# A change to a kernel

A Trainium2 kernel in raw Bass. Each change is traced through the code before it is run; then its result is given, and at the end why.

## The inputs

From the reference program:

~~~python
kernel_name = 'mk_xattn_ffn_d1_seqx_r2_b52df1'
~~~

The reference program's inputs, by name, type and shape:

~~~text
x: float32 [2, 1024, 2048]
pos_BxS: int32 [2, 1024]
ctx_1024: float32 [2, 2048, 512]
L0_xattn_attn_read_w: float32 [512, 3, 4]
L0_xattn_attn_read_g: float32 [1536]
L0_xattn_attn_read_b: float32 [1536]
L0_xattn_qkv_w: float32 [3, 512, 512]
L0_xattn_attn_wod_w: float32 [520, 512]
L0_xattn_attn_wab_w: float32 [112, 512]
L0_xattn_attn_wab_b: float32 [112]
L0_xattn_attn_du_w: float32 [512, 8]
L0_xattn_attn_du_b: float32 [512]
L0_xattn_mlp_read_w: float32 [512, 2, 4]
L0_xattn_mlp_read_g: float32 [1024]
L0_xattn_mlp_read_b: float32 [1024]
L0_xattn_mlp_wod_w: float32 [520, 2048]
L0_xattn_mlp_wab_w: float32 [112, 2048]
L0_xattn_mlp_wab_b: float32 [112]
L0_xattn_mlp_du_w: float32 [512, 8]
L0_xattn_mlp_du_b: float32 [512]
L0_ffn_A: float32 [8, 16, 2048]
L0_ffn_B: float32 [8, 2048, 16]
L0_ffn_Wr: float32 [8, 2048]
L0_ffn_br: float32 [8]
~~~

## The kernel

This version passes the check below. Parts that the changes do not touch are left out, as marked.

~~~python
from contextlib import ExitStack
import numpy as np
import concourse.bass as bass
from concourse import mybir
F32 = mybir.dt.float32
F32R = mybir.dt.float32r
BF16 = mybir.dt.bfloat16
I32 = mybir.dt.int32
ALU = mybir.AluOpType
ACT = mybir.ActivationFunctionType
AX_X = mybir.AxisListType.X
P = 128
B, L, D = 2, 1024, 2048
H, C = 512, 4
NH = 16
HD = H // NH
HALF = HD // 2
# ... lines 18 to 24 left out
T = B * L
NT = T // P
TPB = L // P
BLK = 512
TB = BLK // P
NBLK = T // BLK
# ... lines 31 to 34 left out
HCH = H // P
# ... lines 36 to 40 left out
RD1, RD2 = 3, 2
# ... lines 42 to 157 left out
    def wait_ge(self, sem, value):
        if value > self.met.get(sem.name, 0):
            self.met[sem.name] = value
            self.e.wait_ge(sem, value)
class Steps:
    def __init__(self, sem):
        self.sem, self.n = sem, 0
    def then_inc(self, instruction):
        self.n += 1
        instruction.then_inc(self.sem, 1)
        return self.n
class Ring:
    def __init__(self, banks, emptied, counts=None):
        self.banks, self.sems, self.turn, self.table = banks, emptied, 0, {}
# ... lines 172 to 180 left out
    def sem(self, key):
        return self.sems[self.table[key][0]]
    def before(self, key):
        return self.table[key][1]
    def emptied(self, key):
        return self.table[key][1] + self.table[key][2]
def program(nc, x, xT, pos, inv_freq, ident_in, causal_in, spread_in,
# ... lines 188 to 190 left out
    with ExitStack() as ctx:
        def sem(name):
            return ctx.enter_context(nc.semaphore(name))
        def sems(name, n):
            return [sem(f"{name}{k}") for k in range(n)]
        ps = ctx.enter_context(nc.psum_tensor("ps", [P, 8, 512], F32))
        def dram(name, shape, dt=F32):
            return nc.dram_tensor(name, shape, dt, kind="Internal").ap()
        rope_d = dram("rope_tables", [2, HALF, T])
        qk_d = dram("qk_split", [B, 2, NH, 2, 2, HALF, L])
# ... lines 201 to 205 left out
        v_d = dram("values", [B, P, TPB, H])
        base = (nc.sbuf_base + 31) // 32 * 32
        top = nc.sbuf_usable_end
        place = [base]
        def sb(name, shape, dt=F32):
            size = int(np.prod(shape[1:])) * (2 if dt == BF16 else 4)
            size = (size + 31) // 32 * 32
            assert place[0] + size <= top, (name, place[0] + size - top)
            t = nc.alloc_sbuf_tensor_at(name, shape, dt, offset=place[0])
            place[0] += size
            return t
        def move(dst, src):
            dst, src = (a.bitcast(F32) if a.dtype == F32R else a for a in (dst, src))
            return nc.sync.dma_start(dst, src)
        V, S, G = nc.vector, nc.scalar, nc.gpsimd
        pe, act, dve, pool, sp = (Engine(e) for e in (nc.tensor, nc.scalar, nc.vector, nc.gpsimd, nc.sync))
        dve_own, act_own, pool_own = (Steps(sem(n)) for n in ("dve_own", "act_own", "pool_own"))
        ident = sb("ident", [P, P])
        mhalf = sb("mhalf", [P, 4])
        rstd1 = sb("rstd1", [P, NT])
# ... lines 226 to 248 stand in the diff
        p_my = sb("p_ymoments", [P, 2, RD1, 2])
        p_sc = sb("p_yscale", [P, 2, 4, RD1])
# ... lines 251 to 268 stand in the diff
        rinv = sb("a_rowinv", [P, 4 * TB])
        rb = sb("a_rowinv_wide", [P, 4 * TB, HD])
        rT = sb("a_rowinv_T", [P, BLK])
        a_oT = [sb(f"a_oT{i}", [P, BLK]) for i in range(2)]
        a_pT = [sb(f"a_pT{i}", [P, 4 * TB * BLK]) for i in range(PTR)]
        w_raw = [sb(f"a_w_raw{i}", [P, HCH * P]) for i in range(2)]
        w_two = [sb(f"a_w_two{i}", [P, 2, HCH * P], F32R) for i in range(2)]
        attend_end = place[0]
        NW = 5
        win, w2, w2s = [], [], []
        for k in range(NW):
            start = place[0]
            win.append(sb(f"m_win{k}", [P, 2, HCH, P], F32R))
            end, place[0] = place[0], start
# ... lines 283 to 309 left out
        place[0] = start
# ... lines 311 to 313 left out
        place[0] = keep
# ... lines 315 to 341 left out
        hT_end, place[0] = place[0], hT_place
        hT_lo = sb("m_hT_lo", [P, MCH, BLK], F32R)
        place[0] = hT_end
        assert place[0] <= attend_end, place[0] - attend_end
        f_oT = [oTt[:, :, :]]
        for k, start, end in ((2, yhi_place, hT_place), (3, hT_place, attend_end)):
# ... lines 348 to 355 left out
            g1.append(sb(f"m_first_gate{k}", [P, 4, NA]))
            dlT.append(sb(f"m_first_lowT{k}", [P, P]))
            assert place[0] <= end
        place[0] = y2_place
        hs += [sb(f"m_last_hs{k}", [P, D]) for k in range(2)]
        assert place[0] <= y2_end
        place[0] = yhi_place
        m_x.append(sb("m_last_x", [P, D]))
        ident_loaded = sem("ident_loaded")
        memsets_done, tables_ready = sem("memsets_done"), sem("tables_ready")
        MHALF, ONES1, ZEROS = 1, 2, 2
        READ1, WSUM, WQ, MASKS, READ2, ASUM = 3, 4, 5, 7, 8, 9
        sums_mm = sem("sums_mm")
        emptied = sems("bank_emptied", 8)
# ... lines 370 to 376 stand in the diff
        var1_ready, rstd1_ready, read1_mm, z_ready = (
            sem(n) for n in ("var1_ready", "rstd1_ready", "read1_mm", "z_ready"))
        yvar1_ready, yrstd1_ready, yscale1_ready, y1_ready, turn1_mm = (
            sem(n) for n in ("yvar1_ready", "yrstd1_ready", "yscale1_ready", "y1_ready", "turn1_mm"))
        angles_ready, sines_ready, rope_stored = (
# ... lines 382 to 388 stand in the diff
        inv_ready, wide_ready, wide_turned, o_ready = (
            sem(n) for n in ("inv_ready", "wide_ready", "wide_turned", "o_ready"))
        oT_stored = sems("oT_stored", 2)
        raw_loaded, two_stored, two_ready = sems("raw_loaded", 4), sems("two_stored", 3), sem("two_ready")
        const2_loaded, rep2_loaded = (sem(n) for n in ("const2_loaded", "rep2_loaded"))
        oT_loaded, hs_loaded, mx_loaded = sems("oT_loaded", 4), sems("hs_loaded", 6), sems("mx_loaded", 2)
        hs_stored, out_stored = sems("hs_stored", 4), sems("out_stored", 6)
# ... lines 396 to 400 left out
        quarter_used = sems("quarter_used", 2)
# ... lines 402 to 405 left out
        wt_loaded = sems("wt_loaded", NW)
        mlp_mm, wod2_mm = sem("mlp_mm"), sem("wod2_mm")
        hhi_ready, hlo_ready = sem("hhi_ready"), sem("hlo_ready")
        eA_loaded, eB_loaded = sem("eA_loaded"), sem("eB_loaded")
        emean_ready = sem("emean_ready")
# ... lines 411 to 424 stand in the diff
            for n in range(3):
                pe.wait_ge(tables_ready, n + 1)
                nc.tensor.matmul(ps[:, 4 + n, :], ones1[:, :], flat[:, 512 * n:512 * n + 512],
                                 start=True, stop=True).then_inc(sums_mm, 1)
            zw = RD1 * HPC
            def read(i):
                b = read_bank(i)
                pe.wait_ge(xT_loaded[i % 2], 16 * (i // 2 + 1))
                if b:
                    pe.wait_ge(tables_ready, WSUM)
                pe.wait_ge(z_ready, i - 1 if i <= TB else i)
                for j in range(DCH):
# ... lines 437 to 445 stand in the diff
                    b, i = 4 + k % 4, blk * TB + q
# ... lines 447 to 498 stand in the diff
        def project_dve():
            n48 = DCH * RD1
            dve.wait_ge(rep1_loaded, 32)
            each = n48 // 3
            for n in range(3):
                V.tensor_tensor(read1[:, :, :, :].rearrange("p a b c -> p (a b) c")[:, each * n:each * n + each, :],
                                wrep1[:, each * n:each * n + each].unsqueeze(2).broadcast_to([P, each, HPC]),
                                p_spread[:, :].unsqueeze(1).broadcast_to([P, each, HPC]),
                                ALU.mult).then_inc(tables_ready, 1)
            zw = RD1 * HPC
            def read_a(i):
                s = i % 2
                dve.wait_ge(x_loaded[s], 16 * (i // 2 + 1))
# ... lines 512 to 519 left out
                dve_own.then_inc(V.tensor_scalar(negm1[:, i:i + 1], p_mv[:, s, 0:1], -1.0, None, ALU.mult))
                V.tensor_scalar(p_mv[:, s, 2:3], p_mv[:, s, 1:2], EPS, None, ALU.add).then_inc(var1_ready, 1)
            def centre(i):
# ... lines 523 to 525 left out
                dve.wait_ge(y1_ready, RD1 * (i - 1))
# ... lines 527 to 530 left out
                V.scalar_tensor_tensor(
# ... lines 532 to 534 left out
                    op0=ALU.mult, op1=ALU.add).then_inc(z_ready, 1)
            def moments(i):
# ... lines 537 to 545 left out
                n = dve_own.then_inc(V.tensor_tensor(p_mv[:, s, 3:4], rstd1[:, i:i + 1], rstd1[:, i:i + 1], ALU.mult))
                dve_own.then_inc(V.tensor_tensor(nmr1[:, i:i + 1], rstd1[:, i:i + 1], negm1[:, i:i + 1], ALU.mult))
                dve.wait_ge(dve_own.sem, n)
                V.tensor_scalar(p_sc[:, s, 0, :], p_my[:, s, :, 1], p_mv[:, s, 3:4], EPS,
                                ALU.mult, ALU.add).then_inc(yvar1_ready, 1)
            def scales(i):
                s = i % 2
                dve.wait_ge(yrstd1_ready, i + 1)
                n = dve_own.then_inc(V.tensor_scalar(p_sc[:, s, 2, :], p_sc[:, s, 1, :], rstd1[:, i:i + 1], None, ALU.mult))
                dve.wait_ge(dve_own.sem, n)
                V.scalar_tensor_tensor(out=p_sc[:, s, 3, :], in0=p_my[:, s, :, 0], scalar=-1.0, in1=p_sc[:, s, 2, :],
                                       op0=ALU.mult, op1=ALU.mult).then_inc(yscale1_ready, 1)
            def read_b(i):
                centre(i)
                moments(i)
# ... lines 561 to 579 stand in the diff
                dve_own.then_inc(V.tensor_tensor(rt[:, s, 1, :], ps[:, b2, :], sn_, ALU.mult))
                V.tensor_tensor(rt[:, s, 2, :], ps[:, b2, :], cs, ALU.mult).then_inc(emptied[b2], 1)
            def rotary_tables():
                TWO_PI = 2 * np.pi
                C1 = 6.28125
                C2 = float(np.float32(np.floor((TWO_PI - C1) * 2 ** 21) / 2 ** 21))
                C3 = float(np.float32(TWO_PI - C1 - C2))
# ... lines 587 to 589 left out
                n = dve_own.then_inc(V.tensor_copy(ang[:, :], posi[:, :]))
                dve.wait_ge(dve_own.sem, n)
                n = dve_own.then_inc(V.tensor_scalar(ang[:, :], ang[:, :], invf[:, 0:1], None, ALU.mult))
                dve.wait_ge(dve_own.sem, n)
                n = dve_own.then_inc(V.tensor_scalar(kk[:, :], ang[:, :], 1.0 / TWO_PI, MAGIC, ALU.mult, ALU.add))
                dve.wait_ge(dve_own.sem, n)
                n = dve_own.then_inc(V.tensor_scalar(kk[:, :], kk[:, :], MAGIC, None, ALU.subtract))
# ... lines 597 to 601 left out
                n = dve_own.then_inc(V.tensor_scalar(sn[:, 0, :], ang[:, :], float(np.pi / 2), None, ALU.add))
                dve.wait_ge(dve_own.sem, n)
                n = dve_own.then_inc(V.tensor_scalar(kk[:, :], sn[:, 0, :], PI, -TWO_PI, ALU.is_gt, ALU.mult))
                dve.wait_ge(dve_own.sem, n)
                n = dve_own.then_inc(V.tensor_tensor(sn[:, 0, :], sn[:, 0, :], kk[:, :], ALU.add))
                dve.wait_ge(dve_own.sem, n)
                dve_own.then_inc(V.tensor_scalar(sn[:, 0, :], sn[:, 0, :], PI, -PI, ALU.min, ALU.max))
                V.tensor_scalar(sn[:, 1, :], ang[:, :], PI, -PI, ALU.min, ALU.max).then_inc(angles_ready, 1)
            rotary_tables()
            dve.wait_ge(sums_mm, 3)
            V.tensor_copy(wsum[:, :], ps[:, 4:7, :].rearrange("p a b -> p (a b)")).then_inc(tables_ready, 1)
            read_a(0)
            dve.wait_ge(tables_ready, WSUM)
            for i in range(TB):
                centre(i)
                if i:
# ... lines 618 to 627 stand in the diff
                    V.tensor_copy(identb[:, :], ident[:, :]).then_inc(tables_ready, 1)
                    dve.wait_ge(causal_loaded, 16)
                    V.tensor_copy(causalb[:, :], cf[:, :]).then_inc(tables_ready, 1)
                for step in range(12):
                    if step < 8 and step % 2:
                        rope(blk, step // 2)
                    if blk + 1 < NBLK and step in READ_AT:
                        t, part = READ_AT[step]
                        (read_b if part else read_a)((blk + 1) * TB + t)
                if blk + 1 < NBLK:
                    turn(blk + 1)
        def project_act():
            nc.scalar.dma_start(invf[:, :], inv_freq).then_inc(rope_in_loaded, 16)
            nc.scalar.dma_start(posi[:, :], pos).then_inc(rope_in_loaded, 16)
# ... lines 642 to 648 stand in the diff
                act.wait_ge(rstd1_ready, i - 1)
                act.wait_ge(act_own.sem, act_own.n)
                S.activation(spare, p_x[s][:, :], ACT.Identity, accum_out=m[:, 0:1]).then_inc(total1_ready, 1)
            def squares(i):
                s, m = i % 2, p_mv[:, i % 2, :]
                act.wait_ge(negm1_ready, i)
                act_own.then_inc(S.activation(spare, p_x[s][:, :], ACT.Square, bias=negm1[:, i:i + 1],
                                              accum_out=m[:, 1:2]))
                act.wait_ge(act_own.sem, act_own.n)
                S.activation(m[:, 2:3], m[:, 1:2], ACT.Copy, scale=1.0 / D, bias=EPS).then_inc(x_summed[s], 1)
            def read_b(i):
                s = i % 2
                act.wait_ge(yscale1_ready, i + 1)
                if i >= YR:
                    act.wait_ge(turn1_mm, 12 * ((i - YR) // TB + 1))
                for o in range(RD1):
# ... lines 665 to 688 stand in the diff
            read_b(0)
            squares(2)
            total(3)
            read_b(1)
            squares(3)
# ... lines 694 to 702 stand in the diff
                        values(blk, step - 8)
# ... lines 704 to 710 stand in the diff
            pool.wait_ge(memsets_done, MHALF)
            def negated(i):
                pool.wait_ge(total1_ready, i)
                G.tensor_scalar(negm1[:, i:i + 1], p_mv[:, i % 2, 0:1], -1.0 / D, None, ALU.mult).then_inc(negm1_ready, 1)
            def read_a(i):
# ... lines 716 to 720 left out
                G.tensor_tensor(rstd1[:, i:i + 1], p_mv[:, s, 2:3], mhalf[:, 0:1], ALU.pow).then_inc(rstd1_ready, 1)
            def read_b(i):
# ... lines 723 to 730 stand in the diff
                G.tensor_tensor(rt[:, s, 0, :], rt[:, s, 0, :], rt[:, s, 1, :], ALU.subtract).then_inc(rotated, 1)
# ... lines 732 to 738 stand in the diff
            read_a(1)
            read_b(0)
            negated(2)
            read_b(1)
            read_a(2)
            negated(3)
# ... lines 745 to 757 stand in the diff
            def load(i):
                s = i % 2
                sp.wait_ge(read1_mm, i - 1)
                move(p_xT[s][:, :, :], xT[i]).then_inc(xT_loaded[s], 16)
                sp.wait_ge(x_summed[s], i // 2)
                move(p_x[s][:, :], x[i]).then_inc(x_loaded[s], 16)
# ... lines 764 to 766 left out
            move(gam1[:, :], gamma1_in).then_inc(scale1_loaded, 16)
            move(bet1[:, :], beta1_in).then_inc(scale1_loaded, 16)
            load(2)
            sp.wait_ge(sines_ready, 1)
# ... lines 771 to 815 stand in the diff
        NSETS = len(sets)
        units, unit_at = [], {}
        for si, (f4, q0, qn) in enumerate(sets):
            u = 0
            for qt in range(q0, q0 + qn):
                n_heads = 1 if qt >= 4 else 2 if qt >= 2 else 4
                for h0 in range(0, 4, n_heads):
                    unit_at[si, u] = len(units)
                    units.append((si, u, qt, tuple(range(h0, h0 + n_heads))))
# ... lines 825 to 827 left out
        n_units = [sum(1 for un in units if un[0] == si) for si in range(NSETS)] + [AFTER]
        last_unit_of_set = [max(n for n, un in enumerate(units) if un[0] == si) for si in range(NSETS)]
# ... lines 830 to 879 left out
        def attend_pe():
# ... lines 881 to 898 left out
            def turn(n):
                src = by_head(n, a_p[n % PR][:, :])
                pe.wait_ge(exp_ready, n + 1)
                for p, part in enumerate(parts_of(n)):
                    b = turned.bank((n, p))
                    pe.wait_ge(emptied[b], turned.before((n, p)))
                    for m_, (j, k) in enumerate(part):
                        m = nc.tensor.transpose(ps[:, b, P * m_:P * m_ + P], src[:, j, P * k:P * k + P], ident[:, :])
                    m.then_inc(turn_mm, 1)
# ... lines 908 to 941 left out
        def attend_dve():
# ... lines 943 to 947 left out
            def turn(n):
                si, u, qt, heads = units[n]
                kept, q = kept_of(si), qt - sets[si][1]
                for p, part in enumerate(parts_of(n)):
                    if by_act[n, p]:
                        continue
                    b = turned.bank((n, p))
                    (j0, k0), (j1, k1) = part[0], part[-1]
                    dve.wait_ge(turn_mm, n_turn_mm[n, p])
                    dve.wait_ge(values_mm, si - PTR + 1)
                    V.tensor_copy(kept[:, heads[j0]:heads[j1] + 1, k0:k1 + 1, P * q:P * q + P],
                                  ps[:, b, 0:P * len(part)].rearrange("p (a k b) -> p a k b", a=j1 + 1 - j0, b=P)
                                  ).then_inc(emptied[b], 1)
# ... lines 961 to 988 left out
        def attend_act():
# ... lines 990 to 1001 left out
            def turn(n):
                si, u, qt, heads = units[n]
                kept, q = kept_of(si), qt - sets[si][1]
                for p, part in enumerate(parts_of(n)):
                    if not by_act[n, p]:
                        continue
                    b = turned.bank((n, p))
                    (j0, k0), (j1, k1) = part[0], part[-1]
                    act.wait_ge(turn_mm, n_turn_mm[n, p])
                    act.wait_ge(values_mm, si - PTR + 1)
                    S.activation(kept[:, heads[j0]:heads[j1] + 1, k0:k1 + 1, P * q:P * q + P],
                                 ps[:, b, 0:P * len(part)].rearrange("p (a k b) -> p a k b", a=j1 + 1 - j0, b=P),
                                 ACT.Copy).then_inc(emptied[b], 1)
            def turn_sums(si):
# ... lines 1016 to 1018 left out
                S.activation(rT[:, 0:w], ps[:, b, 0:w], ACT.Copy).then_inc(emptied[b], 1)
# ... lines 1020 to 1035 left out
        def attend_pool():
            for n in range(NU):
                for u in pieces_at(n):
# ... lines 1039 to 1041 left out
                    m = pool_own.then_inc(G.tensor_scalar(w_two[s][:, 0, 0:w], w_raw[r][:, 0:w], 1.0, None, ALU.mult))
                    pool.wait_ge(pool_own.sem, m)
                    G.tensor_tensor(w_two[s][:, 1, 0:w], w_raw[r][:, 0:w], w_two[s][:, 0, 0:w].bitcast(F32),
                                    ALU.subtract).then_inc(two_ready, 1)
                if n == CONSTS_AT:
                    prepare_pool()
        def load_head(n):
            b, h = divmod(n, NH)
            s = n % NS
            src_q = qk_d[b, 0, h].rearrange("a c r t -> (a c r) t")
            src_k = qk_d[b, 1, h].rearrange("a c r t -> a (c r) t")
# ... lines 1053 to 1056 left out
            for r in range(4):
                move(ks[s][32 * r:32 * r + 32, :], src_k[r // 2]).then_inc(slot_loaded[s], 16)
        def load_v(f4):
            b, h4 = divmod(f4, NH // 4)
            s = f4 % VR
            if f4 >= VR:
                sp.wait_ge(values_mm, 3 * (f4 - VR) + 3)
# ... lines 1064 to 1081 stand in the diff
                    sp.wait_ge(two_ready, u - 3)
                    k, r = divmod(u - 2 * MCH, 2)
                    piece = mlp_inT[u] if u < 2 * MCH else wod2T[k][:, HALFW * r:HALFW * r + HALFW]
# ... lines 1085 to 1089 left out
            def store_o(si):
# ... lines 1091 to 1093 left out
                for q in range(qn):
                    move(oT_d[b * TPB + q0 + q, :, h4, :], a_oT[si % 2][:, P * q:P * q + P]).then_inc(oT_stored[si % 2], 16)
# ... lines 1096 to 1127 left out
        def prepare_sp():
# ... lines 1129 to 1132 left out
            for k, (wab, duw, dub) in enumerate(((wab1_b, du1T, du1_b), (wab2_b, du2T, du2_b))):
                sp.wait_ge(memsets_done, ZEROS + 4 * k + 1)
                move(duT[k][0:DR, :], duw).then_inc(const2_loaded, 16)
                move(duT[k][32:33, :], dub.unsqueeze(0)).then_inc(const2_loaded, 16)
                move(gates_b[k][:, DR:ABW], wab.unsqueeze(0).broadcast_to([P, GATES])).then_inc(const2_loaded, 16)
        def prepare_pool():
            for k in range(2):
                G.memset(duT[k][:, :], 0.0).then_inc(memsets_done, 1)
                G.memset(dlT[k][:, :], 0.0).then_inc(memsets_done, 1)
                pool.wait_ge(memsets_done, ZEROS + 4 * k + 2)
                G.memset(dlT[k][32:33, :], 1.0).then_inc(memsets_done, 1)
# ... lines 1144 to 1202 left out
        for what, i, part, q in order:
            first = what == "a" and i < TB
            pair = 2 if first and i % 2 else 4
# ... lines 1206 to 1240 left out
        for blk in range(NBLK):
# ... lines 1242 to 1306 left out
            pe.wait_ge(one.sem((what, i, "turn", q)), one.before((what, i, "turn", q)))
            for j in range(4):
                m = nc.tensor.transpose(bank_of(what, i, "turn", q)[:, P * j:P * j + P],
                                        h[:, P * (4 * q + j):P * (4 * q + j) + P], ident[:, :])
# ... lines 1311 to 1625 left out
            S.activation(tT[n % 2][:, :], bank_of(what, i, "turn", q), ACT.Copy).then_inc(one.sem((what, i, "turn", q)), 1)
        def write_act(what, i, part, q):
# ... lines 1628 to 1655 left out
            if part == "scale":
                if what == "a":
                    act.wait_ge(hs_loaded[h], hs_loads[what, i])
                    S.activation(hs[h][:, :], hs[h][:, :], ACT.Identity, bias=nmr1[:, i:i + 1],
                                 scale=rstd1[:, i:i + 1]).then_inc(hs_scaled, 1)
# ... lines 1661 to 1664 left out
            if part == "norm":
# ... lines 1666 to 1668 left out
                for a in range(2):
                    yv = bank_of(what, i, "read", a).rearrange("p (j o h) -> p j o h", o=RD2, h=HPC)
                    for o in range(RD2):
                        m = S.activation(y2[c][:, o, 256 * a:256 * a + 256].rearrange("p (j h) -> p j h", h=HPC),
                                         yv[:, :, o, :], ACT.Identity, bias=m_sc[:, c, 2, o:o + 1],
                                         scale=m_sc[:, c, 1, o:o + 1])
# ... lines 1675 to 1679 left out
        def expert_act(i, part, q):
            X, m, spare = hs[hs_of["w", i]], e_mv[i % 4], m_x[x_place(i)]
# ... lines 1682 to 1876 left out
def kernel(x, pos_BxS, ctx_1024, L0_xattn_attn_read_w, L0_xattn_attn_read_g, L0_xattn_attn_read_b,
# ... lines 1878 to 1926 left out
    for name, a in arrays.items():
        named[f"in_{name}"] = a
        args.append(nc.dram_tensor(f"in_{name}", a.shape, mybir.dt.from_np(a.dtype), kind="ExternalInput").ap())
# ... lines 1930 to 1933 left out
~~~

## The check

Each version is built for the chip and then run in the instruction-level simulator with its race detector on. The run must end, and the outputs must be finite and agree with the reference within bounds. A version can fail by a data race, a semaphore race, a deadlock, NaN or inf, wrong values, a read of memory that it has not written, or a refusal by the build. The simulator fills memory that was never written with NaN and refuses most reads of bytes that still belong to an earlier tile.

## Change 1, to the kernel above

~~~diff
--- before.py
+++ after.py
@@ -226,23 +226,37 @@
         nmr1 = sb("nmr1", [P, NT])
         keep = place[0]
         negm1 = sb("p_negmean", [P, NT])
-        XR, YR = 2, 6
+        XR, YR, RR = 2, 5, 3
         p_x = [sb(f"p_x{i}", [P, D]) for i in range(XR)]
         p_xT = [sb(f"p_xT{i}", [P, DCH, P]) for i in range(XR)]
         p_z = [sb(f"p_z{i}", [P, DCH, RD1, HPC]) for i in range(2)]
         p_y = [sb(f"p_y{i}", [P, RD1, H]) for i in range(YR)]
         reads_end = place[0]
-        wq = sb("p_wqkv", [P, 3 * HCH, H])
+        whi = sb("p_wqkv_hi", [P, 3 * HCH, H], F32R)
+        wraw_place = place[0]
+        wraw = sb("p_wqkv", [P, 3 * HCH, H])
+        place[0] = wraw_place
+        wlo = sb("p_wqkv_lo", [P, 3 * HCH, H], F32R)
         read1 = sb("p_read1", [P, DCH, RD1, HPC])
         wsum = sb("p_read1_sum", [P, DCH * RD1 * HPC])
         gam1 = sb("p_gamma1", [P, RD1 * HCH])
         bet1 = sb("p_beta1", [P, RD1 * HCH])
-        tab = [sb(f"p_cos_sin{i}", [P, 2, BLK]) for i in range(2)]
-        yT = sb("p_yT", [P, RD1 * HCH, BLK])
-        rt = sb("p_rope", [P, 2, 4, BLK])
-        hi = sb("p_rope_hi", [P, 2, 2, BLK], F32R)
-        lo = sb("p_rope_lo", [P, 2, 2, BLK], F32R)
-        p_v = [sb(f"p_v{i}", [P, TB, H]) for i in range(2)]
+        tab = sb("p_cos_sin", [P, 2, BLK])
+        yh = [sb(f"p_yT_hi{i}", [P, HCH, BLK], F32R) for i in range(2)]
+        yT_place = place[0]
+        yT = [sb(f"p_yT{i}", [P, HCH, BLK]) for i in range(2)]
+        place[0] = yT_place
+        yl = [sb(f"p_yT_lo{i}", [P, HCH, BLK], F32R) for i in range(2)]
+        rt_place = place[0]
+        rt = sb("p_rope", [P, RR, 4, BLK])
+        rt_end, place[0] = place[0], rt_place
+        posi = sb("p_pos_i", [P, T // 8], I32)
+        ang = sb("p_angle", [P, T // 8])
+        kk = sb("p_turns", [P, T // 8])
+        sn = sb("p_sine", [P, 2, T // 8])
+        assert place[0] <= rt_end
+        place[0] = rt_end
+        p_v = sb("p_v", [P, TB, H])
         p_st = sb("p_stats", [P, 2, 4, 6])
         p_mv = sb("p_moments", [P, 2, 8])
         p_sy = sb("p_ystats", [P, 2, RD1, 6])
@@ -251,18 +265,15 @@
         p_spread = sb("p_spread", [P, HPC])
         wrep1 = sb("p_read1_rep", [P, DCH * RD1])
         ones1 = sb("p_ones", [P, P])
-        posi = sb("p_pos_i", [P, T // 8], I32)
         invf = sb("p_inv_freq", [P, 1])
         cf = sb("p_causal_f32", [P, P])
-        ang = sb("p_angle", [P, T // 8])
-        kk = sb("p_turns", [P, T // 8])
-        sn = sb("p_sine", [P, 2, T // 8])
         place[0] = keep
         NS, VR, PR, PTR = 8, 3, 3, 2
         qs = [sb(f"a_q{i}", [P, L], F32R) for i in range(NS)]
         ks = [sb(f"a_k{i}", [P, L], F32R) for i in range(NS)]
-        a_v = [sb(f"a_v{i}", [P, TPB, P]) for i in range(VR)]
+        a_v = [sb(f"a_v{i}", [P, TPB, P]) for i in range(VR - 1)]
         assert place[0] <= reads_end
+        a_v.append(sb(f"a_v{VR - 1}", [P, TPB, P]))
         a_p = [sb(f"a_p{i}", [P, L]) for i in range(PR)]
         negmax = sb("a_negmax", [P, 4, 4])
         rsum = sb("a_rowsum", [P, 2, 4 * TB])
@@ -370,7 +381,7 @@
         rep1_loaded, rope_in_loaded, causal_loaded, scale1_loaded, wq_loaded, wkv_loaded = (
             sem(n) for n in ("rep1_loaded", "rope_in_loaded", "causal_loaded", "scale1_loaded", "wq_loaded",
                              "wkv_loaded"))
-        x_loaded, xT_loaded, tab_loaded = sems("x_loaded", 2), sems("xT_loaded", 2), sems("tab_loaded", 2)
+        x_loaded, xT_loaded, tab_loaded = sems("x_loaded", 2), sems("xT_loaded", 2), sem("tab_loaded")
         x_summed = sems("x_summed", 2)
         total1_ready, square1_ready, negm1_ready = (
             sem(n) for n in ("total1_ready", "square1_ready", "negm1_ready"))
@@ -382,7 +393,9 @@
             sem(n) for n in ("angles_ready", "sines_ready", "rope_stored"))
         qk_mm, v_mm, rotated, hi_ready, lo_ready = (
             sem(n) for n in ("qk_mm", "v_mm", "rotated", "hi_ready", "lo_ready"))
-        split_stored, v_stored = sems("split_stored", 2), sems("v_stored", 2)
+        split_stored, v_stored = sems("split_stored", RR), sem("v_stored")
+        whi_ready, wklo_ready, wvlo_ready = sem("whi_ready"), sem("wklo_ready"), sem("wvlo_ready")
+        y1hi_ready, y1lo_dve, y1lo_pool = sem("y1hi_ready"), sem("y1lo_dve"), sem("y1lo_pool")
         slot_loaded, v_loaded = sems("slot_loaded", NS), sems("v_loaded", 3)
         scores_mm, max_ready, exp_ready, turn_mm, values_mm = (
             sem(n) for n in ("scores_mm", "max_ready", "exp_ready", "turn_mm", "values_mm"))
@@ -411,14 +424,26 @@
         evar_ready, erstd_ready, emax_ready, eexp_ready, elw_ready, elwT_mm, eout_mm = (
             sem(n) for n in ("evar_ready", "erstd_ready", "emax_ready", "eexp_ready", "elw_ready", "elwT_mm", "eout_mm"))
         def turn1_before(blk, k):
-            return 6 * blk + k // 4
+            return 6 * blk + (0, 1, 3)[k // HCH]
         def qk_before(blk, n):
-            return 6 * blk + 3 + n // 4
+            return 6 * blk + (2, 4)[n // 4]
         def v_before(blk):
             return 6 * blk + 5
+        RAW_BY_DVE, LO_BY_DVE = (0, 1, 4, 5), (0, 1)
+        def halves_of(blk, k):
+            s = (3 * blk + k // HCH) % 2
+            return yh[s][:, k % HCH, :], yl[s][:, k % HCH, :], yT[s][:, k % HCH, :]
+        def halves_are_free(e, blk, w):
+            if w == 1:
+                e.wait_ge(v_mm, 4 * blk)
+            else:
+                e.wait_ge(qk_mm, 8 * blk + 2 * w)
+        def rope_stored_before(u, s):
+            return 64 * sum(1 for v in range(u) if v % RR == s)
         def read_bank(i):
             return 4 if i in (1, 3) else 0
         READ_AT = {3 * t: (t, 0) for t in range(TB)} | {3 * t + 1: (t, 1) for t in range(TB)}
+        QSCALE = float(1.0 / np.float32(np.sqrt(HD)))
         def project_pe():
             pe.wait_ge(memsets_done, ONES1)
             flat = read1[:, :, :, :].rearrange("p a b c -> p (a b c)")
@@ -437,9 +462,9 @@
                     m = nc.tensor.matmul(ps[:, b + j // 4, zw * (j % 4):zw * (j % 4) + zw], p_xT[i % 2][:, j, :],
                                          read1[:, j, :, :].rearrange("p a b -> p (a b)"), start=True, stop=True)
                 m.then_inc(read1_mm, 1)
-            def turn(blk):
+            def turn(blk, w):
                 pe.wait_ge(ident_loaded, 16)
-                if blk == 0:
+                if blk == 0 and w == 0:
                     pe.wait_ge(z_ready, TB)
                 def one_of(k, q):
                     o, hc = divmod(k, HCH)
@@ -447,52 +472,76 @@
                     pe.wait_ge(y1_ready, RD1 * i + o + 1)
                     return nc.tensor.transpose(ps[:, b, P * q:P * q + P],
                                                p_y[i % YR][:, o, P * hc:P * hc + P], ident[:, :])
-                if blk == 0:
+                if blk == 0 and w == 0:
                     for q in range(TB):
-                        for k in range(4):
+                        for k in range(HCH):
                             m = one_of(k, q)
                             if q == TB - 1:
                                 m.then_inc(turn1_mm, 1)
-                for k in range(0 if blk else 4, RD1 * HCH):
+                    return
+                for k in range(HCH * w, HCH * w + HCH):
                     pe.wait_ge(emptied[4 + k % 4], turn1_before(blk, k))
                     for q in range(TB):
                         m = one_of(k, q)
                     m.then_inc(turn1_mm, 1)
+            def upper_is_there(blk, k):
+                pe.wait_ge(y1hi_ready, 12 * blk + k + 1)
+            def lower_is_there(blk, k):
+                if k in LO_BY_DVE:
+                    pe.wait_ge(y1lo_dve, len(LO_BY_DVE) * blk + k + 1)
+                else:
+                    pe.wait_ge(y1lo_pool, (12 - len(LO_BY_DVE)) * blk + k - len(LO_BY_DVE) + 1)
             def qkv(blk):
                 for n in range(8):
                     w, oc, half = n // 4, n // 2 % 2, n % 2
                     b = 4 + n % 4
-                    pe.wait_ge(tables_ready, WQ)
+                    if n == 4:
+                        turn(blk, 2)
                     pe.wait_ge(emptied[b], qk_before(blk, n))
                     col = (half * 2 + oc) * P
+                    pe.wait_ge(whi_ready, HCH * w + HCH)
                     if w:
-                        pe.wait_ge(wkv_loaded, 16)
+                        pe.wait_ge(wklo_ready, HCH)
+                    else:
+                        pe.wait_ge(tables_ready, WQ)
                     for ic in range(HCH):
                         k = w * HCH + ic
-                        pe.wait_ge(emptied[4 + k % 4], turn1_before(blk, k) + 1)
-                        m = nc.tensor.matmul(ps[:, b, :], wq[:, k, col:col + P], yT[:, k, :],
-                                             start=(ic == 0), stop=(ic == HCH - 1))
+                        upper_is_there(blk, k)
+                        for j, ww in enumerate((whi, wlo)):
+                            nc.tensor.matmul(ps[:, b, :], ww[:, k, col:col + P], halves_of(blk, k)[0],
+                                             start=(ic == 0 and j == 0), stop=False)
+                    for ic in range(HCH):
+                        k = w * HCH + ic
+                        lower_is_there(blk, k)
+                        m = nc.tensor.matmul(ps[:, b, :], whi[:, k, col:col + P], halves_of(blk, k)[1],
+                                             start=False, stop=(ic == HCH - 1))
                     m.then_inc(qk_mm, 1)
                     yield
                 for q in range(TB):
-                    pe.wait_ge(wkv_loaded, 16)
+                    pe.wait_ge(whi_ready, 3 * HCH)
+                    pe.wait_ge(wvlo_ready, HCH)
                     pe.wait_ge(emptied[4 + q], v_before(blk))
                     for ic in range(HCH):
                         k = 2 * HCH + ic
-                        pe.wait_ge(emptied[4 + k % 4], turn1_before(blk, k) + 1)
-                        m = nc.tensor.matmul(ps[:, 4 + q, :], yT[:, k, P * q:P * q + P], wq[:, k, :],
-                                             start=(ic == 0), stop=(ic == HCH - 1))
+                        upper_is_there(blk, k)
+                        lower_is_there(blk, k)
+                        yhi_, ylo_ = (t[:, P * q:P * q + P] for t in halves_of(blk, k)[0:2])
+                        for j, (y_, ww) in enumerate(((yhi_, whi), (yhi_, wlo), (ylo_, whi))):
+                            m = nc.tensor.matmul(ps[:, 4 + q, :], y_, ww[:, k, :],
+                                                 start=(ic == 0 and j == 0), stop=(ic == HCH - 1 and j == 2))
                     m.then_inc(v_mm, 1)
                     yield
             for i in range(TB + 1):
                 read(i)
-            turn(0)
+            for w in range(2):
+                turn(0, w)
             for blk in range(NBLK):
                 for step, _ in enumerate(qkv(blk)):
                     if blk + 1 < NBLK and step in READ_AT and READ_AT[step][1] == 0 and (blk, step) != (0, 0):
                         read((blk + 1) * TB + READ_AT[step][0])
                 if blk + 1 < NBLK:
-                    turn(blk + 1)
+                    for w in range(2):
+                        turn(blk + 1, w)
         BY_ACT = (1, 2, 3)
         def by_dve(i):
             return sum(1 for j in range(i + 1) if j not in BY_ACT)
@@ -561,19 +610,32 @@
                 scales(i)
             def turn(blk):
                 dve.wait_ge(scale1_loaded, 32)
-                for k in range(1, RD1 * HCH, 2):
+                def raw(k):
                     b = 4 + k % 4
                     dve.wait_ge(turn1_mm, 12 * blk + k + 1)
-                    dve.wait_ge(v_mm, 4 * blk)
-                    V.tensor_scalar(yT[:, k, :], ps[:, b, :], gam1[:, k:k + 1], bet1[:, k:k + 1],
+                    halves_are_free(dve, blk, k // HCH)
+                    dve.wait_ge(y1hi_ready, 12 * blk + k + 1)
+                    V.tensor_scalar(halves_of(blk, k)[2], ps[:, b, :], gam1[:, k:k + 1], bet1[:, k:k + 1],
                                     ALU.mult, ALU.add).then_inc(emptied[b], 1)
+                def lower(k):
+                    b = 4 + k % 4
+                    yhi_, ylo_, whole = halves_of(blk, k)
+                    dve.wait_ge(emptied[b], turn1_before(blk, k) + 1)
+                    V.tensor_tensor(ylo_, whole, yhi_.bitcast(F32), ALU.subtract).then_inc(y1lo_dve, 1)
+                raw(0)
+                raw(1)
+                lower(0)
+                lower(1)
+                raw(4)
+                raw(5)
             def rope(blk, pair):
-                s, u = pair % 2, 4 * blk + pair
+                u = 4 * blk + pair
+                s = u % RR
                 b1, b2 = 4 + 2 * pair % 4, 5 + 2 * pair % 4
-                cs, sn_ = tab[blk % 2][:, 0, :], tab[blk % 2][:, 1, :]
+                cs, sn_ = tab[:, 0, :], tab[:, 1, :]
                 dve.wait_ge(qk_mm, 8 * blk + 2 * pair + 1)
-                dve.wait_ge(tab_loaded[blk % 2], 32 * (blk // 2 + 1))
-                dve.wait_ge(lo_ready, 2 * u - 2)
+                dve.wait_ge(tab_loaded, 32 * (blk + 1))
+                dve.wait_ge(split_stored[s], rope_stored_before(u, s))
                 dve_own.then_inc(V.tensor_tensor(rt[:, s, 0, :], ps[:, b1, :], cs, ALU.mult))
                 V.tensor_tensor(rt[:, s, 3, :], ps[:, b1, :], sn_, ALU.mult).then_inc(emptied[b1], 1)
                 dve.wait_ge(qk_mm, 8 * blk + 2 * pair + 2)
@@ -618,10 +680,16 @@
                     scales(i - 1)
                 moments(i)
             scales(TB - 1)
-            dve.wait_ge(wq_loaded, 16)
-            V.tensor_scalar(wq[:, 0:HCH, :], wq[:, 0:HCH, :], float(1.0 / np.float32(np.sqrt(HD))), None,
-                            ALU.mult).then_inc(tables_ready, 1)
+            for k in range(HCH):
+                dve.wait_ge(whi_ready, k + 1)
+                m = V.scalar_tensor_tensor(out=wlo[:, k, :], in0=wraw[:, k, :], scalar=QSCALE,
+                                           in1=whi[:, k, :].bitcast(F32), op0=ALU.mult, op1=ALU.subtract)
+            m.then_inc(tables_ready, 1)
             turn(0)
+            for k in range(HCH, 2 * HCH):
+                dve.wait_ge(whi_ready, k + 1)
+                V.tensor_tensor(wlo[:, k, :], wraw[:, k, :], whi[:, k, :].bitcast(F32),
+                                ALU.subtract).then_inc(wklo_ready, 1)
             for blk in range(NBLK):
                 if blk == NBLK - 1:
                     dve.wait_ge(ident_loaded, 16)
@@ -642,7 +710,7 @@
             act.wait_ge(angles_ready, 1)
             S.activation(sn[:, :, :], sn[:, :, :], ACT.Sin).then_inc(sines_ready, 1)
             S.preload_act_table_set(ACT_SET)
-            spare = p_v[0][:, :, :].rearrange("p a b -> p (a b)")
+            spare = p_v[:, :, :].rearrange("p a b -> p (a b)")
             def total(i):
                 s, m = i % 2, p_mv[:, i % 2, :]
                 act.wait_ge(x_loaded[s], 16 * (i // 2 + 1))
@@ -665,24 +733,34 @@
                     m = S.activation(p_y[i % YR][:, o, :].rearrange("p (a b) -> p a b", b=HPC), p_z[s][:, :, o, :],
                                      ACT.Identity, bias=p_sc[:, s, 3, o:o + 1], scale=p_sc[:, s, 2, o:o + 1])
                     m.then_inc(y1_ready, 1)
-            def turn(blk):
+            def weights_upper(w):
+                for k in range(HCH * w, HCH * w + HCH):
+                    act.wait_ge(wkv_loaded if w else wq_loaded, 16)
+                    S.activation(whi[:, k, :], wraw[:, k, :], ACT.Copy,
+                                 scale=1.0 if w else QSCALE).then_inc(whi_ready, 1)
+            def turn(blk, w):
                 act.wait_ge(scale1_loaded, 32)
-                for k in range(0, RD1 * HCH, 2):
+                for k in range(HCH * w, HCH * w + HCH):
                     b = 4 + k % 4
+                    yhi_, ylo_, whole = halves_of(blk, k)
                     act.wait_ge(turn1_mm, 12 * blk + k + 1)
-                    act.wait_ge(v_mm, 4 * blk)
-                    S.activation(yT[:, k, :], ps[:, b, :], ACT.Identity, bias=bet1[:, k:k + 1],
-                                 scale=gam1[:, k:k + 1]).then_inc(emptied[b], 1)
+                    halves_are_free(act, blk, w)
+                    S.activation(yhi_, ps[:, b, :], ACT.Identity, bias=bet1[:, k:k + 1],
+                                 scale=gam1[:, k:k + 1]).then_inc(y1hi_ready, 1)
+                    if k not in RAW_BY_DVE:
+                        S.activation(whole, ps[:, b, :], ACT.Identity, bias=bet1[:, k:k + 1],
+                                     scale=gam1[:, k:k + 1]).then_inc(emptied[b], 1)
             def round_rope(blk, pair):
-                s, u = pair % 2, 4 * blk + pair
-                act.wait_ge(split_stored[s], 64 * (2 * blk + pair // 2))
+                u = 4 * blk + pair
+                s = u % RR
                 for h in range(2):
                     act.wait_ge(rotated, 2 * u + h + 1)
-                    S.activation(hi[:, s, h, :], rt[:, s, 2 * h, :], ACT.Copy).then_inc(hi_ready, 1)
+                    S.activation(rt[:, s, 2 * h + 1, :].bitcast(F32R), rt[:, s, 2 * h, :],
+                                 ACT.Copy).then_inc(hi_ready, 1)
             def values(blk, q):
                 act.wait_ge(v_mm, 4 * blk + q + 1)
-                act.wait_ge(v_stored[blk % 2], 16 * (blk // 2))
-                S.activation(p_v[blk % 2][:, q, :], ps[:, 4 + q, :], ACT.Copy).then_inc(emptied[4 + q], 1)
+                act.wait_ge(v_stored, 16 * blk)
+                S.activation(p_v[:, q, :], ps[:, 4 + q, :], ACT.Copy).then_inc(emptied[4 + q], 1)
             total(1)
             squares(1)
             total(2)
@@ -694,9 +772,16 @@
             read_b(2)
             read_b(3)
             act.wait_ge(act_own.sem, act_own.n)
-            turn(0)
+            weights_upper(0)
+            for w in range(2):
+                turn(0, w)
+            weights_upper(1)
             for blk in range(NBLK):
                 for step in range(12):
+                    if step == 3:
+                        turn(blk, 2)
+                        if blk == 0:
+                            weights_upper(2)
                     if step < 8 and step % 2:
                         round_rope(blk, step // 2)
                     if step >= 8:
@@ -704,7 +789,8 @@
                     if blk + 1 < NBLK and step in READ_AT and READ_AT[step][1]:
                         read_b((blk + 1) * TB + READ_AT[step][0])
                 if blk + 1 < NBLK:
-                    turn(blk + 1)
+                    for w in range(2):
+                        turn(blk + 1, w)
         def project_pool():
             G.memset(mhalf[:, :], -0.5).then_inc(memsets_done, 1)
             G.memset(ones1[:, :], 1.0).then_inc(memsets_done, 1)
@@ -723,8 +809,15 @@
                 s = i % 2
                 pool.wait_ge(yvar1_ready, i + 1)
                 G.tensor_tensor(p_sc[:, s, 1, :], p_sc[:, s, 0, :], mhalf[:, 0:RD1], ALU.pow).then_inc(yrstd1_ready, 1)
+            def lower(blk, ks):
+                for k in ks:
+                    yhi_, ylo_, whole = halves_of(blk, k)
+                    pool.wait_ge(emptied[4 + k % 4], turn1_before(blk, k) + 1)
+                    pool.wait_ge(y1hi_ready, 12 * blk + k + 1)
+                    G.tensor_tensor(ylo_, whole, yhi_.bitcast(F32), ALU.subtract).then_inc(y1lo_pool, 1)
             def rope(blk, pair):
-                s, u = pair % 2, 4 * blk + pair
+                u = 4 * blk + pair
+                s = u % RR
                 b1, b2 = 4 + 2 * pair % 4, 5 + 2 * pair % 4
                 pool.wait_ge(emptied[b1], qk_before(blk, 2 * pair) + 1)
                 pool.wait_ge(emptied[b2], qk_before(blk, 2 * pair + 1) + 1)
@@ -732,7 +825,7 @@
                 G.tensor_tensor(rt[:, s, 2, :], rt[:, s, 2, :], rt[:, s, 3, :], ALU.add).then_inc(rotated, 1)
                 for h in range(2):
                     pool.wait_ge(hi_ready, 2 * u + h + 1)
-                    G.tensor_tensor(lo[:, s, h, :], rt[:, s, 2 * h, :], hi[:, s, h, :].bitcast(F32),
+                    G.tensor_tensor(rt[:, s, 2 * h, :].bitcast(F32R), rt[:, s, 2 * h, :], rt[:, s, 2 * h + 1, :],
                                     ALU.subtract).then_inc(lo_ready, 1)
             read_a(0)
             negated(1)
@@ -745,13 +838,23 @@
             read_a(3)
             read_b(2)
             read_b(3)
+            lower(0, range(2, 2 * HCH))
             for blk in range(NBLK):
                 for step in range(12):
                     if step < 8 and step % 2:
                         rope(blk, step // 2)
+                    if step == 3:
+                        lower(blk, range(2 * HCH, 3 * HCH))
+                        if blk == 0:
+                            for k in range(2 * HCH, 3 * HCH):
+                                pool.wait_ge(whi_ready, k + 1)
+                                G.tensor_tensor(wlo[:, k, :], wraw[:, k, :], whi[:, k, :].bitcast(F32),
+                                                ALU.subtract).then_inc(wvlo_ready, 1)
                     if blk + 1 < NBLK and step in READ_AT:
                         t, part = READ_AT[step]
                         (read_b if part else read_a)((blk + 1) * TB + t)
+                if blk + 1 < NBLK:
+                    lower(blk + 1, range(2, 2 * HCH))
         def project_sp():
             move(p_spread[:, :], spread_in).then_inc(rep1_loaded, 16)
             move(wrep1[:, :], read1_in).then_inc(rep1_loaded, 16)
@@ -771,45 +874,46 @@
             for w in range(2):
                 move(rope_d[w].rearrange("f (k t) -> k f t", k=8), sn[:, w, :]).then_inc(rope_stored, 16)
             load(3)
-            move(wq[:, 0:HCH, :], qkvT[:, 0:HCH, :]).then_inc(wq_loaded, 16)
+            move(wraw[:, 0:HCH, :], qkvT[:, 0:HCH, :]).then_inc(wq_loaded, 16)
             load(TB)
-            move(wq[:, HCH:3 * HCH, :], qkvT[:, HCH:3 * HCH, :]).then_inc(wkv_loaded, 16)
+            move(wraw[:, HCH:3 * HCH, :], qkvT[:, HCH:3 * HCH, :]).then_inc(wkv_loaded, 16)
             sp.wait_ge(rope_stored, 32)
             def load_tab(blk):
-                s = blk % 2
-                if blk >= 2:
-                    sp.wait_ge(emptied[7], qk_before(blk - 2, 7) + 1)
+                if blk:
+                    sp.wait_ge(emptied[7], qk_before(blk - 1, 7) + 1)
                 for w in range(2):
-                    move(tab[s][:, w, :], rope_d[w, :, blk * BLK:(blk + 1) * BLK].unsqueeze(0).broadcast_to(
-                        [P // HALF, HALF, BLK])).then_inc(tab_loaded[s], 16)
+                    move(tab[:, w, :], rope_d[w, :, blk * BLK:(blk + 1) * BLK].unsqueeze(0).broadcast_to(
+                        [P // HALF, HALF, BLK])).then_inc(tab_loaded, 16)
             def store_qk(blk, pair):
                 w, oc = divmod(pair, 2)
-                s, u = pair % 2, 4 * blk + pair
+                u = 4 * blk + pair
+                s = u % RR
                 b, t0 = divmod(blk * BLK, L)
                 for h in range(2):
                     sp.wait_ge(hi_ready, 2 * u + h + 1)
-                    move(qk_d[b, w, 8 * oc:8 * oc + 8, 0, h, :, t0:t0 + BLK], hi[:, s, h, :]).then_inc(split_stored[s], 16)
+                    move(qk_d[b, w, 8 * oc:8 * oc + 8, 0, h, :, t0:t0 + BLK],
+                         rt[:, s, 2 * h + 1, :]).then_inc(split_stored[s], 16)
                     sp.wait_ge(lo_ready, 2 * u + h + 1)
-                    move(qk_d[b, w, 8 * oc:8 * oc + 8, 1, h, :, t0:t0 + BLK], lo[:, s, h, :]).then_inc(split_stored[s], 16)
+                    move(qk_d[b, w, 8 * oc:8 * oc + 8, 1, h, :, t0:t0 + BLK],
+                         rt[:, s, 2 * h, :]).then_inc(split_stored[s], 16)
             load_tab(0)
             load(TB + 1)
             move(cf[:, :], causal_in).then_inc(causal_loaded, 16)
-            load_tab(1)
             for blk in range(NBLK):
                 for step in range(12):
                     if step < 8 and step % 2:
                         store_qk(blk, step // 2)
+                    if blk == NBLK - 1 and step == 3:
+                        load_first_heads()
                     if blk + 1 < NBLK and step in READ_AT and READ_AT[step][1]:
                         i = (blk + 1) * TB + READ_AT[step][0] + 2
                         if i < NT:
                             load(i)
                 b, t0 = divmod(blk * BLK, L)
+                if blk + 1 < NBLK:
+                    load_tab(blk + 1)
                 sp.wait_ge(emptied[7], v_before(blk) + 1)
-                move(v_d[b, :, t0 // P:t0 // P + TB, :], p_v[blk % 2][:, :, :]).then_inc(v_stored[blk % 2], 16)
-                if blk + 2 < NBLK:
-                    load_tab(blk + 2)
-                if blk == NBLK - 2:
-                    load_first_heads()
+                move(v_d[b, :, t0 // P:t0 // P + TB, :], p_v[:, :, :]).then_inc(v_stored, 16)
         PROJECT_EMPTIED = 6 * NBLK
         fours = B * NH // 4
         sets = [(f4, q0, qn) for f4 in range(fours) for q0, qn in ((0, 4), (4, 2), (6, 2))]
@@ -1064,18 +1168,18 @@
             move(a_v[s][:, :, :], v_d[b, :, :, P * h4:P * h4 + P]).then_inc(v_loaded[s], 16)
         def load_first_heads():
             sp.wait_ge(turn1_mm, 12 * NBLK)
-            for s in range(2):
-                sp.wait_ge(split_stored[s], 64 * 2 * (L // BLK))
-                sp.wait_ge(v_stored[s], 16)
+            for s in range(RR):
+                sp.wait_ge(split_stored[s], rope_stored_before(4 * (L // BLK), s))
+            sp.wait_ge(v_stored, 16 * (L // BLK))
             load_head(0)
             load_head(1)
             load_v(0)
             load_head(2)
             load_head(3)
         def attend_sp():
-            for s in range(2):
-                sp.wait_ge(split_stored[s], 64 * 2 * NBLK)
-                sp.wait_ge(v_stored[s], 16 * (NBLK // 2))
+            for s in range(RR):
+                sp.wait_ge(split_stored[s], rope_stored_before(4 * NBLK, s))
+            sp.wait_ge(v_stored, 16 * NBLK)
             sp.wait_ge(v_mm, 4 * NBLK)
             def load_raw(u):
                 if u < PIECES:
~~~

### Trace

1. Hunks in order.
- SBUF: YR 6→5, RR=3; `whi`, `wraw` with `wlo` on the same bytes; one `tab`; `yh`, `yT` with `yl` on the same bytes; `rt` has 3 slots, with `posi/ang/kk/sn` inside slot 0; one `p_v`.
- `a_v[2]` moves past the `reads_end` assert.
- Semaphores: single `tab_loaded` and `v_stored`, 3 `split_stored`, six new.
- `turn1_before`, `qk_before` reordered; `halves_of`, `halves_are_free`, `rope_stored_before`.
- PE: `turn(blk, w)`, three F32R passes into banks 4–7.
- DVE: `raw`, `lower`, `rope` wait, `wlo` for q and k.
- ACT: `weights_upper`, `turn`, hi half into `rt[2h+1]`.
- Pool: `lower`, `wlo` for v, lo half in place.
- SP: `load_tab`, stores, `load_first_heads` moved.

2. Space per partition, taking DCH=16 and HPC=32 from the shapes (their lines are left out). Before `keep` 672; `negm1` 64; `p_x` 16384; `p_xT` 16384; `p_z` 12288; `p_y` 30720; `whi` 24576; `wraw` 24576; `read1`, `wsum` 12288; gamma, beta 128; `tab` 4096; `yh` 16384; `yT` 16384; `rt` 24576; `p_v` 8192; small tiles 1952. The total is 209664. The Trainium skill, "SBUF — State Buffer", gives about 208 KiB usable, leaving about 3,200 bytes beside these tensors. `posi..sn` take 5120 of 24576. `reads_end` is keep+75840; `qs`, `ks` and two `a_v` end at 73728. Both asserts hold.

3. Bank turns per block, by `emptied[b]`: turn w0 enters at 6blk, w1 at +1, qk n<4 at +2, w2 at +3, qk n≥4 at +4, v at +5. PE issues them in that order, with `turn(blk, 2)` at `n == 4`. Each use has one increment: k in (0,1,4,5) by DVE `raw`, the other k by ACT's `whole`, qk by DVE `rope`, v by `values`. That is six per block, so `PROJECT_EMPTIED` = 24 stands.

4. Can ACT and DVE read one bank together? The Trainium skill, "PSUM — Partial Sum Buffer", counts read against read as a collision. For k=0, ACT reads bank 4 into `yhi_` and raises `y1hi_ready`; `raw` has `dve.wait_ge(y1hi_ready, 12 * blk + k + 1)` before its read. PE reuses the bank only after DVE's increment, hence after both reads.

5. Slots `s = (3*blk + w) % 2`. Block 0: 0,1,0; block 1: 1,0,1; block 3: 1,0,1. The previous user of (blk,0) is (blk−1,1), last read by qk n=7, and the wait is `qk_mm` 8blk. For (blk,1) it is (blk−1,2), wait `v_mm` 4blk. For (blk,2) it is (blk,0), wait 8blk+4. ACT and DVE both call `halves_are_free`. Those matmuls waited on `lower_is_there`, so the reads by `lower` are finished as well.

6. Lower counts. DVE gives k=0,1: 2blk+k+1. Pool gives 2..7, then 8..11: block 0 has k=2→1, k=11→10; block 3 has k=11→40, equal to `10*blk + k − 1`. Pool's k=4 waits `emptied[4]` ≥ 6blk+2, which is DVE's `raw(4)`. DVE's `lower(0)` reads its own `whole` after waiting `emptied[4]` ≥ 6blk+1, a true semaphore wait on the same engine.

7. Names over shared bytes. `wraw` is written by the two DMAs; ACT reads chunk k, then `wlo[:, k]` is written in place after `whi_ready` k+1, and no later line reads `wraw[:, k]`. `yT` is rewritten each round before `lower` reads it, and `yl` is written before PE reads it. PE waits `tables_ready` WQ=5 (three `read1` parts, `wsum`, then the last `wlo`), `wklo_ready` 4, `wvlo_ready` 4. The PSUM page cited in step 4 calls the VectorE queue strict FIFO but gives no completion order for it, so the single increment after four writes to disjoint chunks is the least covered spot.

8. Rope slots. Pool computes rt0−rt1 (`rotated` 2u+1) and rt2+rt3 (2u+2). ACT overwrites rt1 and rt3 only after those counts. Pool overwrites rt0 and rt2 after `hi_ready`. For u=3, s=0, DVE waits `split_stored[0]` 64; for u=15, s=0, it waits 320 (u=0,3,6,9,12). Each value is the full total issued on that slot. The removed `lo_ready` wait is implied, since the stores wait on it. The first write over `sn` follows `tab_loaded` 32, and that load is issued after `sp.wait_ge(rope_stored, 32)`.

9. Single `tab` and `p_v`. `load_tab(1)` waits `emptied[7]` ≥ 5, raised by the last product of `rope(0,3)`. DVE waits 64 for block 1 and 128 for block 3; the next pair of loads cannot start before that rope. `values(1,q)` waits `v_stored` 16, and the next store waits `emptied[7]` ≥ 12, so one store is in flight at a time. `spare` serves tiles 1–3 only and ends at the `act_own` wait.

10. Is there a cycle around step 3? ACT's `turn(blk,2)` stands before `round_rope(blk,1)` and needs PE's turn, which needs 6blk+3 from DVE ropes 0 and 1. Those need `tab` and the stores of u−3, all earlier. DVE's `read_b` at step 1 needs Pool's `read_b`, behind Pool's rope 0, which needs DVE's rope 0, earlier on DVE, and of ACT step 1 only. Pool's rope 1 then gets `hi_ready`, and `lower(8..11)` follows before v. With YR=5, ACT's `read_b(5)` at step 4 waits `turn1_mm` 12, reached at n=4; `read_b(8)` at step 1 of block 1 also waits 12, long met. At the start, `weights_upper(0)` feeds DVE's q loop, then `raw(0)` frees bank 4 for `turn(0,1)`. Every chain points backwards.

11. `load_first_heads` at block 3, step 3. It waits `turn1_mm` 48, which needs ropes u=12,13, and those need the stores of u=9,10, already issued. It writes `qs[0..3]`, `ks[0..3]` and `a_v[0]`, all below `reads_end`, whose readers end with the last turn. Its waits 192, 192, 128 cover u=0..7, and `v_stored` 32 covers batch 0. `a_v[2]` overlaps `whi`, and `attend_sp` waits `v_mm` 16 before its own loads. The placement of `identb` and `causalb` is left out.

12. Operands and values. Both matmul operands are F32R, the output is 512 fp32 columns, and `start` is set on the first matmul of each group only. Pool touches SBUF alone. `move` sees F32 views of `rt`, so no cast lands on the SP queue. The sum hi·hi + lo·hi + hi·lo drops only lo·lo, and QSCALE enters both `whi` and `wlo` for q. On the rounding of an F32R write the Trainium skill does not say.

13. No fault was found in the printed lines. The riskiest new access is the reuse of `yT`/`yl` and `yh` across three weights in two slots, closed by `halves_are_free`; next is the shared bank read, closed by the `y1hi_ready` wait. The remaining doubt lies in the margin of about 3,200 bytes, the single increment of step 7 and the unseen placements. The version is expected to pass.

Verdict before the run: it passes the check (chance of passing: 70 in 100).

### Result

The version passed the check. It also gave the right result on a Trainium2 chip.

## Why change 1 passed

A near version failed with a data race:

~~~text
PsumBankConflict: PSUM bank conflict (core 0): DVE READ(ps) and the earlier Activation READ(ps) both use PSUM bank 4, partitions 0-31, and nothing orders them: the earlier instruction is Activation instruction #29 and engine DVE is only synchronized with Activation instructions through #28.
Prior Instruction I-9892 : ACT Activation wait:S[turn1_mm]>=1 out=[dt.float32r@p_yT_hi0_73_set:[[2048, 128], [1, 512]]] in=[dt.float32@ps_set+2048:[[4096, 128], [1, 512]], dt.float32@p_beta1_71_set:[[12, 128], [1, 1]], dt.float32@p_gamma1_70_set:[[12, 128], [1, 1]], 0] func=ActivationFunctionType.Identity  update:S[y1hi_ready]++1
[cut]
~~~

From that version to this one:

~~~diff
--- before.py
+++ after.py
@@ -482,6 +482,4 @@
                 for k in range(HCH * w, HCH * w + HCH):
                     pe.wait_ge(emptied[4 + k % 4], turn1_before(blk, k))
-                    if k - HCH in RAW_BY_DVE:
-                        pe.wait_ge(y1hi_ready, 12 * blk + k - HCH + 1)
                     for q in range(TB):
                         m = one_of(k, q)
@@ -501,6 +499,4 @@
                         turn(blk, 2)
                     pe.wait_ge(emptied[b], qk_before(blk, n))
-                    if n < 4 and n + HCH in RAW_BY_DVE:
-                        upper_is_there(blk, n + HCH)
                     col = (half * 2 + oc) * P
                     pe.wait_ge(whi_ready, HCH * w + HCH)
@@ -619,4 +615,5 @@
                     dve.wait_ge(turn1_mm, 12 * blk + k + 1)
                     halves_are_free(dve, blk, k // HCH)
+                    dve.wait_ge(y1hi_ready, 12 * blk + k + 1)
                     V.tensor_scalar(halves_of(blk, k)[2], ps[:, b, :], gam1[:, k:k + 1], bet1[:, k:k + 1],
                                     ALU.mult, ALU.add).then_inc(emptied[b], 1)
@@ -625,5 +622,4 @@
                     yhi_, ylo_, whole = halves_of(blk, k)
                     dve.wait_ge(emptied[b], turn1_before(blk, k) + 1)
-                    dve.wait_ge(y1hi_ready, 12 * blk + k + 1)
                     V.tensor_tensor(ylo_, whole, yhi_.bitcast(F32), ALU.subtract).then_inc(y1lo_dve, 1)
                 raw(0)
~~~

The weakest place was PSUM banks 4 and 5 after a transpose. For k in `RAW_BY_DVE` = (0, 1, 4, 5) two engines now read one bank: ACT writes `yhi_` from `ps[:, b, :]`, and DVE's `raw` writes `whole` from it. In the kernel before the change ACT took the even k and DVE the odd k, so each turn had one reader.

The rule comes from the Trainium skill, "PSUM — Partial Sum Buffer": two engines on one bank and quadrant collide, a read against a read included. The message agrees with it.

The line that keeps it right is `dve.wait_ge(y1hi_ready, 12 * blk + k + 1)` in `raw`, placed before the `tensor_scalar`. In the near version that wait stood in `lower`, so `raw(0)` waited only on `turn1_mm` and `halves_are_free`, the same waits as ACT's read. The message names I-9892, the ACT activation into `p_yT_hi0` that waits `turn1_mm` >= 1 and raises `y1hi_ready`, against a DVE read of bank 4, likely `raw(0)` of block 0.

The wait in `raw` also means `emptied[b]` follows both reads, which covers PE's reuse of the bank. `lower` waits on that `emptied[b]`, so it too sees `yhi_` written.

The trace in hindsight. Step 4 decided it: it named the shared read of bank 4 and quoted the `y1hi_ready` wait in `raw`, the line the near version had moved. Step 13 ranked it second, behind slot reuse. Step 2 rested on DCH=16 and HPC=32, inferred from the shapes, and on the page's approximate limit; its sum 209664 recounts. Step 11 left out the placement of `identb` and `causalb`. The build settles the space doubt. The detector accepted the single increment of step 7 and the unseen placements; the correct chip run shows no harm from them, without proving an order.

To carry over. When a change gives a PSUM bank and quadrant a second reading engine, check that a semaphore wait that covers the first engine's read stands before the second engine's read of the bank, since a wait further down or on PE's reuse leaves the two reads unordered.
